# A change to a kernel

A Trainium2 kernel in raw Bass. Each change is traced through the code before it is run; then its result is given, and at the end why.

## The inputs

From the reference program:

~~~python
kernel_name = 'mk_seq_postln_d1_jaxref_r8_f57cc1'
~~~

The reference program's inputs, by name, type and shape:

~~~text
L0_attn_hidden_states: float32 [2, 512, 512]
L0_attn_up_w: float32 [128, 512]
L0_attn_gate_w: float32 [128, 512]
L0_attn_local_point: float32 [128]
L0_attn_local_approx_output: float32 [512, 128]
L0_attn_fuse_weight: float32 [512, 128, 6]
L0_attn_discount_factor: float32 [6]
L0_attn_ffn_gate_w: float32 [1248, 512]
L0_attn_ffn_up_w: float32 [1248, 512]
L0_attn_ffn_down_w: float32 [512, 1248]
L0_ffn_w1: float32 [1376, 512]
L0_ffn_w2: float32 [1376, 512]
L0_ffn_w3: float32 [512, 1376]
~~~

## The kernel

This version passes the check below. Lines that stand in the diff are not repeated here, as marked.

~~~python
from contextlib import ExitStack
import numpy as np
import concourse.bass as bass
from concourse import mybir
F32 = mybir.dt.float32
F32R = mybir.dt.float32r
BF16 = mybir.dt.bfloat16
ALU = mybir.AluOpType
ACT = mybir.ActivationFunctionType
AX_X = mybir.AxisListType.X
P = 128
TOK = 1024
D = 512
DC = D // P
HALF = 512
TT = TOK // P
S = 128
G = 6
F1 = 1248
F2 = 1376
C1 = -(-F1 // P)
C2 = -(-F2 // P)
KEEP_FROM = 5
THD = 2.5
EPS = 1e-5
BLOCK = 64
TINY = 1.1754943508222875e-38
CODE = np.array([-1.0, -0.6961928009986877, -0.5250730514526367, -0.39491748809814453, -0.28444138169288635,
                 -0.18477343022823334, -0.09105003625154495, 0.0, 0.07958029955625534, 0.16093020141124725,
                 0.24611230194568634, 0.33791524171829224, 0.44070982933044434, 0.5626170039176941,
                 0.7229568362236023, 1.0], dtype=np.float32)
BOUND = (CODE[:-1] + CODE[1:]) * np.float32(0.5)
NB = len(BOUND)
STEEP = 2.0 ** 60
def code_rises():
    rises = []
    for k in range(NB):
        r = np.float32(CODE[k + 1] - CODE[k])
        near = (r, np.nextafter(r, np.float32(2)), np.nextafter(r, np.float32(0)))
        rises.append(float([x for x in near if np.float32(CODE[k] + x) == CODE[k + 1]][0]))
    return rises
# ... lines 42 to 95 stand in the diff
            return ctx.enter_context(nc.sbuf_tensor(name, shape, dt))
        def sem(name):
            return ctx.enter_context(nc.semaphore(name))
        x_hi, x_lo = sb("x_hi", [P, DC, TOK], F32R), sb("x_lo", [P, DC, TOK], F32R)
        R = sb("R", [P, TT, D])
        h = sb("h", [P, C2 * TOK])
        w_hi, w_lo = sb("w_hi", [P, 2, 1024], F32R), sb("w_lo", [P, 2, 1024], F32R)
        l_hi, l_lo = sb("l_hi", [P, 2, TOK], F32R), sb("l_lo", [P, 2, TOK], F32R)
        w3T = sb("w3T", [P, C2 * D])
        Q = sb("Q", [P, C2, UW])
        acc = sb("acc", [P, 2, UW])
        NR = 3
        relu = sb("relu", [P, NR, UW], BF16)
        amax, rcp = sb("amax", [P, UNITS, UW // BLOCK]), sb("rcp", [P, UNITS, UW // BLOCK])
        ident = sb("ident", [P, P])
        point_sb, disc, fact = sb("point_sb", [P, 1]), sb("disc", [P, G]), sb("fact", [P, G])
        stats, mv = sb("stats", [P, TT, 6]), sb("mv", [P, TT, 2])
        std = sb("std", [P, 5, TT])
        PS = ctx.enter_context(nc.psum_tensor("PS", [P, 8, 512], F32))
        xT_raw = h[:, 0:DC * TOK].rearrange("p (c t) -> p c t", c=DC)
        up, delta, ta, tb, kept = (h[:, (DC + i) * TOK:(DC + i + 1) * TOK] for i in range(5))
        term_tile = [up, ta, tb, ta, tb, ta, tb]
        def w_raw(j):
            return w3T[:, (j % RAW_SLOTS) * 1024:(j % RAW_SLOTS) * 1024 + 1024]
        def job_shape(j):
            kind, f = JOBS[j]
            if kind in ("pre",):
                return P, 2 * DC * P
            if kind == "fuse":
# ... lines 125 to 133 stand in the diff
        s_R = sem("s_R")
        s_raw = [sem(f"s_raw{i}") for i in range(RAW_SLOTS)]
        s_q = [sem(f"s_q{i}") for i in range(C2)]
        s_out = sem("s_out")
        s_fact = sem("s_fact")
        s_xh, s_xl = sem("s_xh"), sem("s_xl")
        s_whi = sem("s_whi")
        s_wlo = sem("s_wlo")
        s_wlo4 = sem("s_wlo4")
# ... lines 143 to 148 stand in the diff
        s_keep = sem("s_keep")
        s_pair = sem("s_pair")
        s_silu = sem("s_silu")
        s_h = sem("s_h")
        s_l_used = sem("s_l_used")
        s_tile = sem("s_tile")
        s_y = sem("s_y")
        s_st, s_ln, s_sqrt, s_norm = sem("s_st"), sem("s_ln"), sem("s_sqrt"), sem("s_norm")
        s_xtr = sem("s_xtr")
        s_prep = sem("s_prep")
        s_nrm = sem("s_nrm")
        s_relu = sem("s_relu")
        s_step = sem("s_step")
        s_dq = sem("s_dq")
        s_tr = sem("s_tr")
        s_w3tr = sem("s_w3tr")
# ... lines 165 to 175 stand in the diff
            kind, f = JOBS[j - 2]
            if kind == "pre":
                eng.wait_ge(s_pre, 1)
            elif kind in ("in", "nf4in"):
                eng.wait_ge(s_pair, 2 * (f + 1) + (2 * C1 if kind == "nf4in" else 0))
            else:
# ... lines 182 to 194 stand in the diff
                kind, f = JOBS[j]
                if j >= RAW_SLOTS:
                    sp.wait_ge(s_wlo, j - RAW_SLOTS + 1)
                p, n = job_shape(j)
                src = {"pre": lambda: w_pre, "fuse": lambda: w_fuse[f], "in": lambda: w_in[:, f * 1024:f * 1024 + n],
# ... lines 200 to 215 stand in the diff
                load_job(j)
            sp.dma_start(R[:], xN).then_inc(s_R, 16)
            sp.dma_start(ident[:], ident_in).then_inc(s_ident, 16)
            for u in range(2, C2):
                load_unit(u)
            for j in range(RAW_SLOTS, RAW_JOBS):
# ... lines 222 to 229 stand in the diff
            sp.wait_ge(s_out, 16 * TT)
        @block.scalar
        def _(act):
            def copy(dst, src, **kw):
                return nc.scalar.activation(dst, src, ACT.Copy, **kw)
            def step_functions(key):
# ... lines 236 to 247 stand in the diff
                act.wait_ge(s_raw[j % RAW_SLOTS], 16 * (j // RAW_SLOTS + 1))
                wait_w_slot(act, j)
# ... lines 250 to 256 stand in the diff
            def silu(i, layer):
                f, half, g = i // 2, i % 2, i + (layer - 1) * 2 * C1
                p, bank = rows(f, F1 if layer == 1 else F2), 2 * ((i + 1) % 3)
                act.wait_ge(s_pair, g + 1)
                if layer == 2 and i == 0:
# ... lines 262 to 274 stand in the diff
                act.wait_ge(s_t, m + 1)
                if m >= 2:
                    wait_stage2(act, m - 2)
                scale = {} if m == 0 else {"scale": fact[:, m - 1:m]}
                copy(l_hi[:, m % 2, :], term_tile[m], **scale).then_inc(s_lhi, 1)
                step_functions(("term", m))
            split_raw(JOB["in", 0])
            for i in range(2 * C1):
                if i % 2 == 0 and i // 2 + 1 < C1:
                    split_raw(JOB["in", i // 2 + 1])
                step_functions(("pair", 1, i))
                silu(i, 1)
            for f in range(C1):
# ... lines 288 to 296 stand in the diff
                wait_w_slot(act, j)
                copy(w_hi[:, j % 2, 0:2 * DC * m].rearrange("p (c m) -> p c m", m=m),
                     PS[:, 6:8, :].rearrange("p b (c m) -> p (b c) m", m=P)[:, :, 0:m]).then_inc(s_whi, 1)
            split_nf4(0)
            for t in range(TT):
                act.wait_ge(s_xtr, t + 1)
                copy(x_hi[:, :, t * P:(t + 1) * P],
                     PS[:, t % 6, :].rearrange("p (c t) -> p c t", c=DC)).then_inc(s_xh, 1)
            for i in range(2 * C2):
                step_functions(("pair", 2, i))
                silu(i, 2)
# ... lines 308 to 327 stand in the diff
                                     ACT.Sqrt).then_inc(s_sqrt, 1)
        @block.vector
        def _(dve):
            v = nc.vector
            small = [0]
            def link(ins):
                small[0] += 1
# ... lines 335 to 364 stand in the diff
                        v.scalar_tensor_tensor(sum_, step, RISE[k], sum_, ALU.min, ALU.add).then_inc(s_step, 1)
            def gate_times_up(i, layer):
                f, half, g = i // 2, i % 2, i + (layer - 1) * 2 * C1
                p, bank = rows(f, F1 if layer == 1 else F2), 2 * ((i + 1) % 3)
                hv = h[0:p, f * TOK + half * HALF:f * TOK + (half + 1) * HALF]
                dve.wait_ge(s_silu, g + 1)
                v.tensor_tensor(hv, PS[0:p, bank + 1, :], hv, ALU.mult).then_inc(s_h, 1)
            def add_tiles(n0, tiles):
# ... lines 373 to 382 stand in the diff
                for t in tiles:
                    dve.wait_ge(s_st, small[0])
                    ins = v.bn_aggr(mv[:, t, :], stats[:, t, :])
                    ins.then_inc(s_st, 1)
                small[0] += len(tiles)
                dve.wait_ge(s_st, small[0])
                var, root, inv, tmp, tmp2 = (std[:, r, a:b] for r in range(5))
                v.tensor_scalar(var, mv[:, a:b, 1], EPS, None, ALU.add).then_inc(s_ln, 1)
                dve.wait_ge(s_sqrt, sq)
                link(v.reciprocal(inv, root))
                link(v.tensor_tensor(tmp, inv, inv, ALU.mult))
                link(v.tensor_tensor(tmp2, tmp, var, ALU.mult))
                link(v.tensor_scalar(tmp, tmp2, -0.5, 1.5, ALU.mult, ALU.add))
                link(v.tensor_tensor(tmp2, inv, tmp, ALU.mult))
                for t in tiles:
                    v.tensor_scalar(R[:, t, :], R[:, t, :], mv[:, t, 0:1], std[:, 4, t:t + 1], ALU.subtract,
                                    ALU.mult).then_inc(s_norm, 1)
            for c in range(DC):
# ... lines 401 to 406 stand in the diff
            v.tensor_scalar(delta, PS[:, 2:4, :].rearrange("p b n -> p (b n)"), point_sb[:, 0:1], None,
                            ALU.subtract).then_inc(s_pre_read, 1)
            dve.wait_ge(s_pre_read, 1)
            v.scalar_tensor_tensor(kept, delta, THD, delta, ALU.is_le, ALU.mult).then_inc(s_keep, 1)
            dve.wait_ge(s_keep, 1)
            v.scalar_tensor_tensor(kept, delta, -THD, kept, ALU.is_ge, ALU.mult).then_inc(s_keep, 1)
            for m in range(G + 1):
                if m < G:
                    dve.wait_ge(s_t, m + 1)
                    if m >= 2:
                        dve.wait_ge(s_lhi, m)
                    if m + 1 == KEEP_FROM:
                        dve.wait_ge(s_keep, 2)
                    v.tensor_tensor(term_tile[m + 1], term_tile[m], kept if m + 1 == KEEP_FROM else delta,
                                    ALU.mult).then_inc(s_t, 1)
                dve.wait_ge(s_lhi, m + 1)
                if m == 1:
                    dve.wait_ge(s_fact, 1)
                if m >= 2:
                    wait_stage2(dve, m - 2)
                scale = 1.0 if m == 0 else fact[:, m - 1:m]
                v.scalar_tensor_tensor(l_lo[:, m % 2, :], term_tile[m], scale, l_hi[:, m % 2, :].bitcast(F32),
                                       ALU.mult, ALU.subtract).then_inc(s_llo_t, 1)
                add_steps(("term", m))
            dve.wait_ge(s_R, 16)
            add_tiles(0, range(TT))
            for i in range(2 * C1):
                add_steps(("pair", 1, i))
# ... lines 435 to 444 stand in the diff
                wait_w_slot(dve, j)
                n = 2 * DC * m
                v.tensor_tensor(w_lo[:, j % 2, 0:n].rearrange("p (c m) -> p c m", m=m),
                                PS[:, 6:8, :].rearrange("p b (c m) -> p (b c) m", m=P)[:, :, 0:m],
                                w_hi[:, j % 2, 0:n].bitcast(F32).rearrange("p (c m) -> p c m", m=m),
                                ALU.subtract).then_inc(s_wlo4, 1)
            lo_nf4(0)
            for t in range(TT):
                dve.wait_ge(s_xh, DC + t + 1)
                v.tensor_tensor(x_lo[:, :, t * P:(t + 1) * P],
                                PS[:, t % 6, :].rearrange("p (c t) -> p c t", c=DC),
                                x_hi[:, :, t * P:(t + 1) * P].bitcast(F32), ALU.subtract).then_inc(s_xl, 1)
            for i in range(2 * C2):
                add_steps(("pair", 2, i))
# ... lines 459 to 470 stand in the diff
            def scale_units(key):
# ... lines 472 to 488 stand in the diff
                wait_w_slot(pool, j)
# ... lines 490 to 502 stand in the diff
            lo_raw(JOB["in", 0])
            for i in range(2 * C1):
                if i % 2 == 0 and i // 2 + 1 < C1:
                    lo_raw(JOB["in", i // 2 + 1])
                scale_units(("pair", 1, i))
            for f in range(C1):
# ... lines 509 to 533 stand in the diff
                    pe.wait_ge(s_wlo4, JOBS[j][1] + 1)
                else:
                    pe.wait_ge(s_wlo, lo_jobs_raw(j))
            def project(j, kind, half, bank, m):
                wh = w_hi[:, j % 2, 0:2 * DC * m].rearrange("p (g c m) -> p g c m", g=2, c=DC)
                wl = w_lo[:, j % 2, 0:2 * DC * m].rearrange("p (g c m) -> p g c m", g=2, c=DC)
                for c in range(DC):
                    xs = slice(half * HALF, (half + 1) * HALF)
                    last = product(PS[0:m, bank, :], wh[:, kind, c, :], wl[:, kind, c, :], x_hi[:, c, xs],
                                   x_lo[:, c, xs], c == 0, c == DC - 1)
                return last
            def pair(i, layer, job):
                f, half, m = i // 2, i % 2, rows(i // 2, F1 if layer == 1 else F2)
                bank = 2 * ((i + 1) % 3)
                if half == 0:
                    wait_job(job)
                if i >= 3:
                    pe.wait_ge(s_h, i - 2 + (layer - 1) * 2 * C1)
                elif layer == 1:
                    pe.wait_ge(s_y, bank + 2)
                else:
                    pe.wait_ge(s_xl, DC + (4 if i == 0 else TT))
                project(job, 0, half, bank, m)
                last = project(job, 1, half, bank + 1, m)
# ... lines 558 to 582 stand in the diff
                    for c in range(DC):
                        last = t_.transpose(PS[:, 6 + g_, c * P:c * P + m],
                                            Q[0:m, f, g_ * D + c * P:g_ * D + (c + 1) * P], ident[0:m, 0:m])
                last.then_inc(s_tr, 1)
            wait_job(0)
            wh0 = w_hi[:, 0, :].rearrange("p (g c m) -> p g c m", g=2, c=DC)
            wl0 = w_lo[:, 0, :].rearrange("p (g c m) -> p g c m", g=2, c=DC)
            for c in range(DC):
                pe.wait_ge(s_xh, c + 1)
                pe.wait_ge(s_xl, c + 1)
                for kind in range(2):
                    for half in range(2):
                        xs = slice(half * HALF, (half + 1) * HALF)
                        last = product(PS[:, 2 * kind + half, :], wh0[:, kind, c, :], wl0[:, kind, c, :],
                                       x_hi[:, c, xs], x_lo[:, c, xs], c == 0, c == DC - 1)
            last.then_inc(s_pre, 1)
            pe.wait_ge(s_pre_read, 1)
            for m in range(G + 1):
                stage2(("fuse", m), m == 0, m == G)
            for i in range(2 * C1):
                pair(i, 1, JOB["in", i // 2])
            pe.wait_ge(s_h, 2 * C1)
            for f in range(C1):
                stage2(("out", f), f == 0, f == C1 - 1)
            pe.wait_ge(s_ident, 16)
            pe.wait_ge(s_y, 2 * TT)
            transpose_nf4(0)
            for t in range(TT):
                pe.wait_ge(s_norm, t + 1)
                if t >= 6:
                    pe.wait_ge(s_xl, DC + t - 5)
                for c in range(DC):
                    last = t_.transpose(PS[:, t % 6, c * P:(c + 1) * P], R[:, t, c * P:(c + 1) * P], ident[:])
                last.then_inc(s_xtr, 1)
            for i in range(2 * C2):
# ... lines 618 to 640 stand in the diff
    import concourse.bacc as bacc
    from concourse.bass_utils import run_bass_kernel_spmd
    def a(t):
        return np.asarray(t)
    def chunks_in(*ws):
        width = ws[0].shape[0]
        parts = []
        for f in range(-(-width // P)):
            m = min(P, width - f * P)
            both = np.stack([w[f * P:f * P + m].reshape(m, DC, P) for w in ws])
            parts.append(both.transpose(3, 0, 2, 1).reshape(P, 2 * DC * m))
        return np.ascontiguousarray(np.concatenate(parts, axis=1))
    x = a(L0_attn_hidden_states)
    x2 = x.reshape(TOK, D)
    fuse = a(L0_attn_fuse_weight)
    arrays = {
        "xT": np.ascontiguousarray(x2.T.reshape(DC, P, TOK).transpose(1, 0, 2)),
        "xN": np.ascontiguousarray(x2.reshape(TT, P, D).transpose(1, 0, 2)),
        "w_pre": chunks_in(a(L0_attn_up_w), a(L0_attn_gate_w)),
        "w_fuse": np.ascontiguousarray(np.stack([a(L0_attn_local_approx_output).T]
                                                + [fuse[:, :, g].T for g in range(G)])),
        "w_in": chunks_in(a(L0_attn_ffn_gate_w), a(L0_attn_ffn_up_w)),
        "w_out": np.ascontiguousarray(a(L0_attn_ffn_down_w).T),
        "point": a(L0_attn_local_point).reshape(S, 1),
        "discount": a(L0_attn_discount_factor).reshape(1, G),
        "w1": np.ascontiguousarray(a(L0_ffn_w1)),
        "w2": np.ascontiguousarray(a(L0_ffn_w2)),
        "w3": np.ascontiguousarray(a(L0_ffn_w3)).reshape(D // 2, PAIR),
        "ident_in": np.eye(P, dtype=np.float32),
    }
    nc = bacc.Bacc("TRN2", target_bir_lowering=False, num_devices=1)
    args = {name: nc.dram_tensor(name, v.shape, mybir.dt.from_np(v.dtype), kind="ExternalInput").ap()
            for name, v in arrays.items()}
    out = nc.dram_tensor("out", (TOK, D), F32, kind="ExternalOutput").ap()
    build(nc, **args, out=out)
    r = run_bass_kernel_spmd(nc, [arrays], core_ids=[0])
    return r.results[0]["out"].reshape(x.shape)
~~~

## The check

Each version is built for the chip and then run in the instruction-level simulator with its race detector on. The run must end, and the outputs must be finite and agree with the reference within bounds. A version can fail by a data race, a semaphore race, a deadlock, NaN or inf, wrong values, a read of memory that it has not written, or a refusal by the build. The simulator fills memory that was never written with NaN and refuses most reads of bytes that still belong to an earlier tile.

## Change 1, to the kernel above

~~~diff
--- before.py
+++ after.py
@@ -42,54 +42,72 @@
 RISE = code_rises()
 UW = 1024
 PAIR = 2 * F2
-W3_UNITS = [(q, a, min(UW, PAIR - a)) for q in range(2) for a in range(0, PAIR, UW)]
-UNITS = C2 + len(W3_UNITS)
-def unit_shape(u):
-    if u < C2:
-        return u, min(P, F2 - u * P), UW
-    q, a, width = W3_UNITS[u - C2]
-    return 3 * q + a // UW, P, width
+PAIR_BLOCKS = PAIR // BLOCK
+ROW_BLOCKS = PAIR_BLOCKS // 2
+W3_PARTS = 3
+NARROW = ROW_BLOCKS // W3_PARTS
+UNITS = C2 + 2 * W3_PARTS
+def unit_rows(u):
+    return min(P, F2 - u * P) if u < C2 else P
+def unit_width(u):
+    return UW if u < C2 or (u - C2) % W3_PARTS == 2 else 2 * NARROW * BLOCK
+def w3_unit_of(q, c):
+    return C2 + W3_PARTS * q + min(2, (2 * c + 2) // NARROW)
 STEPS = [(u, k) for _, u, k in sorted((NB * u + 1.8 * k, u, k) for u in range(UNITS) for k in range(NB))]
 FIRST = {u: STEPS.index((u, 0)) for u in range(UNITS)}
 LAST = {u: STEPS.index((u, NB - 1)) for u in range(UNITS)}
-PREP = {u: max(0, FIRST[u] - 8) for u in range(UNITS)}
+LEAD = 6
+PREP = {u: max(0, FIRST[u] - LEAD) for u in range(UNITS)}
 PREPS = {s: [u for u in range(UNITS) if PREP[u] == s] for s in range(len(STEPS))}
-TERM_STEPS, PAIR_STEPS, DOWN_STEPS, FFN_STEPS = 3, 4.25, 4, 5
+START_STEPS, TERM_STEPS, PAIR_STEPS, DOWN_STEPS, NORM_STEPS, FFN_STEPS, LAST_STEPS = 8, 3, 4.25, 4, 2, 4, 2.3
+AHEAD = 2
 def deal():
-    done, plan = 0, {}
+    done, plan, most = 0, {}, PREP[C2]
     def give(key, upto):
         nonlocal done
-        upto = min(len(STEPS), max(done, int(upto)))
+        upto = min(most, max(done, int(upto)))
         plan[key] = (done, upto)
         done = upto
+    give("start", START_STEPS)
     for m in range(G + 1):
         give(("term", m), done + TERM_STEPS)
     base = done
     for i in range(2 * C1):
         give(("pair", 1, i), base + PAIR_STEPS * (i + 1))
+    base = done
     for f in range(C1):
-        give(("down", 1, f), done + DOWN_STEPS)
-    give(("norm", 1), max(done, LAST[0] + 1))
+        give(("down", 1, f), base + DOWN_STEPS * (f + 1))
+    give("norm", max(done + NORM_STEPS, LAST[0] + 1))
     base = done
     for i in range(2 * C2):
-        f = i // 2
-        need = LAST[min(f + 1, C2 - 1)] + 1 if i % 2 == 0 else 0
-        most = PREP[C2] if i < 3 else PREP[C2 + 3] if i < 9 else len(STEPS)
-        give(("pair", 2, i), min(max(base + FFN_STEPS * (i + 1), need), most))
-    give(("w3", 0), LAST[C2 + 2] + 1)
-    give(("w3", 1), len(STEPS))
+        need = LAST[min(i // 2 + 1, C2 - 1)] + 1 if i % 2 == 0 else 0
+        most = PREP[C2] if i < 3 else PREP[C2 + W3_PARTS] if i < 9 else len(STEPS)
+        give(("pair", 2, i), max(base + FFN_STEPS * (i + 1), need))
+    give("w3", LAST[w3_unit_of(0, AHEAD - 1)] + 1)
+    base = done
+    for n in range(2 * C2):
+        ahead = min(n + AHEAD, 2 * C2 - 1)
+        give(("down", 2, n), max(base + LAST_STEPS * (n + 1), LAST[w3_unit_of(ahead // C2, ahead % C2)] + 1))
+    assert done == len(STEPS)
     return plan
 PLAN = deal()
 JOBS = ([("pre", 0)] + [("fuse", m) for m in range(G + 1)] + [("in", f) for f in range(C1)]
-        + [("out", f) for f in range(C1)] + [("nf4in", f) for f in range(C2)] + [("nf4out", f) for f in range(C2)])
+        + [("out", f) for f in range(C1)] + [("nf4in", f) for f in range(C2)]
+        + [("nf4out", n) for n in range(2 * C2)])
 JOB = {job: j for j, job in enumerate(JOBS)}
 RAW_JOBS = 1 + (G + 1) + 2 * C1
 RAW_SLOTS = 5
 LHS = {("fuse", m): m for m in range(G + 1)}
 LHS.update({("out", f): G + 1 + f for f in range(C1)})
-LHS.update({("nf4out", f): G + 1 + C1 + f for f in range(C2)})
+LHS.update({("nf4out", n): G + 1 + C1 + n for n in range(2 * C2)})
+LASTS = [G, G + C1, G + C1 + C2, G + C1 + 2 * C2]
+ADD_FIRST = C2
+VECTOR_LO = C2 + 6
 def rows(f, width):
     return min(P, width - f * P)
+def job_rows(job):
+    kind, f = job
+    return P if kind == "fuse" else rows(f, F1) if kind == "out" else rows(f % C2, F2)
 def build(nc, xT, xN, w_pre, w_fuse, w_in, w_out, point, discount, w1, w2, w3, ident_in, out):
     with ExitStack() as ctx:
         def sb(name, shape, dt=F32):
@@ -125,9 +143,7 @@
                 return P, D
             if kind == "in":
                 return P, 2 * DC * rows(f, F1)
-            if kind == "nf4in":
-                return P, 2 * DC * rows(f, F2)
-            return rows(f, F1 if kind == "out" else F2), D
+            return rows(f, F1), D
         s_point = sem("s_point")
         s_ident = sem("s_ident")
         s_x = [sem(f"s_x{c}") for c in range(DC)]
@@ -143,6 +159,7 @@
         s_lhi = sem("s_lhi")
         s_llo_t = sem("s_llo_t")
         s_llo_h = sem("s_llo_h")
+        s_llo_v = sem("s_llo_v")
         s_pre = sem("s_pre")
         s_pre_read = sem("s_pre_read")
         s_t = sem("s_t")
@@ -165,11 +182,10 @@
         s_w3T = sem("s_w3T")
         block = ctx.enter_context(nc.Block())
         def wait_stage2(eng, n):
-            lasts = [G, G + C1, G + C1 + C2]
-            if n in lasts:
-                eng.wait_ge(s_tile, TT * (lasts.index(n) + 1))
+            if n in LASTS:
+                eng.wait_ge(s_tile, TT * (LASTS.index(n) + 1))
             else:
-                eng.wait_ge(s_l_used, n + 1 - sum(1 for x in lasts if x < n))
+                eng.wait_ge(s_l_used, n + 1 - sum(1 for x in LASTS if x < n))
         def wait_w_slot(eng, j):
             if j < 2:
                 return
@@ -182,13 +198,44 @@
                 wait_stage2(eng, LHS[JOBS[j - 2]])
         def lo_jobs_raw(j):
             return sum(1 for kind, _ in JOBS[:j + 1] if kind != "nf4in")
-        def quant_view(u):
-            slot, p, width = unit_shape(u)
-            return Q[0:p, slot, 0:width]
-        def scale_view(t, u):
-            _, p, width = unit_shape(u)
-            n = width // BLOCK
-            return t[0:p, u, 0:n].unsqueeze(2).broadcast_to([p, n, BLOCK])
+        def unit_count(u):
+            return sum(2 if x >= C2 and (x - C2) % W3_PARTS == 2 else 1 for x in range(u + 1))
+        def scaled(u):
+            return 3 * unit_count(u)
+        normalised = quantised = unit_count
+        def w3_tile(q):
+            return Q[:, W3_PARTS * q:W3_PARTS * (q + 1), :].rearrange("p a n -> p (a n)")
+        def unit_read(u):
+            if u < C2:
+                return Q[0:unit_rows(u), u, :]
+            q, a = divmod(u - C2, W3_PARTS)
+            row = ROW_BLOCKS * BLOCK
+            if a < 2:
+                return w3_tile(q)[:, 0:2 * row].rearrange("p (r n) -> p r n", r=2)[
+                    :, :, a * NARROW * BLOCK:(a + 1) * NARROW * BLOCK]
+            return w3_tile(q)[:, BLOCK:BLOCK + 2 * row].rearrange("p (r n) -> p r n", r=2)[
+                :, :, (2 * NARROW - 1) * BLOCK:]
+        def unit_parts(u):
+            p = unit_rows(u)
+            if u < C2:
+                return [(Q[0:p, u, :].rearrange("p (b e) -> p b e", e=BLOCK), 0, UW // BLOCK)]
+            q, a = divmod(u - C2, W3_PARTS)
+            if a < 2:
+                return [(unit_read(u).rearrange("p r (b e) -> p r b e", e=BLOCK), 0, 2 * NARROW)]
+            first = w3_tile(q)[:, 2 * NARROW * BLOCK:3 * NARROW * BLOCK]
+            second = w3_tile(q)[:, PAIR - (NARROW + 1) * BLOCK:PAIR]
+            return [(first.rearrange("p (b e) -> p b e", e=BLOCK), 0, NARROW),
+                    (second.rearrange("p (b e) -> p b e", e=BLOCK), NARROW + 1, NARROW + 1)]
+        def per_block(t, u, b, n):
+            v = t[0:unit_rows(u), u, b:b + n]
+            return v.rearrange("p (r b) -> p r b", r=2) if n == 2 * NARROW else v
+        def spread(t, u, b, n):
+            v, p = per_block(t, u, b, n), unit_rows(u)
+            if n == 2 * NARROW:
+                return v.unsqueeze(3).broadcast_to([p, 2, NARROW, BLOCK])
+            return v.unsqueeze(2).broadcast_to([p, n, BLOCK])
+        def out_bank(q, t):
+            return t // 2 if q == 0 else (4, 5, 0, 1)[t // 2]
         @block.sync
         def _(sp):
             def load_job(j):
@@ -200,16 +247,15 @@
                        "out": lambda: w_out[f * P:f * P + p, :]}[kind]()
                 sp.dma_start(w_raw(j)[0:p, 0:n], src).then_inc(s_raw[j % RAW_SLOTS], 16)
             def load_unit(u):
-                _, p, _ = unit_shape(u)
+                p = unit_rows(u)
                 sp.dma_start(Q[0:p, u, 0:D], w1[u * P:u * P + p, :]).then_inc(s_q[u], 16)
                 sp.dma_start(Q[0:p, u, D:2 * D], w2[u * P:u * P + p, :]).then_inc(s_q[u], 16)
             load_job(0)
             for c in range(DC):
                 sp.dma_start(xT_raw[:, c, :], xT[:, c, :]).then_inc(s_x[c], 16)
-                if c == 0:
-                    load_unit(0)
-                    sp.dma_start(point_sb[:], point).then_inc(s_point, 16)
-                    sp.dma_start(disc[:], discount.broadcast_to([P, G])).then_inc(s_point, 16)
+            sp.dma_start(point_sb[:], point).then_inc(s_point, 16)
+            sp.dma_start(disc[:], discount.broadcast_to([P, G])).then_inc(s_point, 16)
+            load_unit(0)
             load_job(1)
             load_unit(1)
             for j in range(2, RAW_SLOTS):
@@ -222,8 +268,7 @@
                 load_job(j)
             for q in range(2):
                 sp.wait_ge(s_tr, 3 * q + 3)
-                sp.dma_start(Q[:, 3 * q:3 * q + 3, :].rearrange("p a n -> p (a n)")[:, 0:PAIR],
-                             w3[q * P:(q + 1) * P, :]).then_inc(s_q[3 * q], 16)
+                sp.dma_start(w3_tile(q)[:, 0:PAIR], w3[q * P:(q + 1) * P, :]).then_inc(s_q[3 * q], 16)
             for t in range(TT):
                 sp.wait_ge(s_norm, TT + t + 1)
                 sp.dma_start(out[t * P:(t + 1) * P, :], R[:, t, :]).then_inc(s_out, 16)
@@ -236,12 +281,17 @@
                 a, b = PLAN[key]
                 for s in range(a, b):
                     u, k = STEPS[s]
-                    _, p, width = unit_shape(u)
+                    p, width = unit_rows(u), unit_width(u)
                     if k == 0:
-                        act.wait_ge(s_nrm, u + 1)
+                        act.wait_ge(s_nrm, normalised(u))
+                        if u >= C2 and (u - C2) % W3_PARTS == 2:
+                            act.wait_ge(s_dq, quantised(u - 2))
                     if s >= NR:
                         act.wait_ge(s_step, s - NR + 1)
-                    nc.scalar.activation(relu[0:p, s % NR, 0:width], quant_view(u), ACT.Relu, scale=STEEP,
+                    dst = relu[0:p, s % NR, 0:width]
+                    if u >= C2:
+                        dst = dst.rearrange("p (r n) -> p r n", r=2)
+                    nc.scalar.activation(dst, unit_read(u), ACT.Relu, scale=STEEP,
                                          bias=float(-BOUND[k]) * STEEP).then_inc(s_relu, 1)
             def split_raw(j):
                 p, n = job_shape(j)
@@ -250,7 +300,7 @@
                 copy(w_hi[0:p, j % 2, 0:n], w_raw(j)[0:p, 0:n]).then_inc(s_whi, 1)
             def split_h(job):
                 kind, f = job
-                p, n = rows(f, F1 if kind == "out" else F2), LHS[job]
+                f, p, n = f % C2, job_rows(job), LHS[job]
                 act.wait_ge(s_h, 2 * (f + 1) + (2 * C1 if kind == "nf4out" else 0))
                 wait_stage2(act, n - 2)
                 copy(l_hi[0:p, n % 2, :], h[0:p, f * TOK:(f + 1) * TOK]).then_inc(s_lhi, 1)
@@ -262,13 +312,14 @@
                     act.wait_ge(s_llo_h, C1)
                 nc.scalar.activation(h[0:p, f * TOK + half * HALF:f * TOK + (half + 1) * HALF], PS[0:p, bank, :],
                                      ACT.Silu).then_inc(s_silu, 1)
-            act.wait_ge(s_point, 32)
-            nc.scalar.activation(fact[:], disc[:], ACT.Exp, scale=-1.0).then_inc(s_fact, 1)
             for c in range(DC):
                 act.wait_ge(s_x[c], 16)
                 copy(x_hi[:, c, :], xT_raw[:, c, :]).then_inc(s_xh, 1)
                 if c == 0:
                     split_raw(0)
+            act.wait_ge(s_point, 32)
+            nc.scalar.activation(fact[:], disc[:], ACT.Exp, scale=-1.0).then_inc(s_fact, 1)
+            step_functions("start")
             act.wait_ge(s_fact, 1)
             for m in range(G + 1):
                 split_raw(JOB["fuse", m])
@@ -288,9 +339,9 @@
                 split_raw(JOB["out", f])
                 split_h(("out", f))
                 step_functions(("down", 1, f))
-            step_functions(("norm", 1))
             act.wait_ge(s_ln, 1)
             nc.scalar.activation(std[:, 1, :], std[:, 0, :], ACT.Sqrt).then_inc(s_sqrt, 1)
+            step_functions("norm")
             def split_nf4(f):
                 j, m = JOB["nf4in", f], rows(f, F2)
                 act.wait_ge(s_tr, f + 1)
@@ -308,20 +359,25 @@
                 if i % 2 == 0 and i // 2 + 1 < C2:
                     split_nf4(i // 2 + 1)
             act.wait_ge(s_wlo, RAW_JOBS)
-            for q in range(2):
-                step_functions(("w3", q))
-                for c in range(C2):
-                    m, n = rows(c, F2), q * C2 + c
-                    act.wait_ge(s_w3tr, n + 1)
-                    dst = w3T[0:m, c * D + q * 2 * P:c * D + (q + 1) * 2 * P].rearrange("p (j r) -> p r j", r=2)
-                    copy(dst, PS[0:m, 6 + n % 2, 0:2 * P].rearrange("p (r j) -> p r j", r=2)).then_inc(s_w3T, 1)
-            for c in range(C2):
-                j, p = JOB["nf4out", c], rows(c, F2)
-                if c == 0:
-                    act.wait_ge(s_w3T, 2 * C2)
+            step_functions("w3")
+            def fetch_w3(n):
+                q, c = divmod(n, C2)
+                m = rows(c, F2)
+                act.wait_ge(s_w3tr, n + 1)
+                dst = w3T[0:m, c * D + q * 2 * P:c * D + (q + 1) * 2 * P].rearrange("p (j r) -> p r j", r=2)
+                copy(dst, PS[0:m, 6 + n % 2, 0:2 * P].rearrange("p (r j) -> p r j", r=2)).then_inc(s_w3T, 1)
+            for n in range(AHEAD):
+                fetch_w3(n)
+            for n in range(2 * C2):
+                j, p, (q, c) = JOB["nf4out", n], job_rows(("nf4out", n)), divmod(n, C2)
+                step_functions(("down", 2, n))
+                if n + AHEAD < 2 * C2:
+                    fetch_w3(n + AHEAD)
+                act.wait_ge(s_w3T, n + 1)
                 wait_w_slot(act, j)
-                copy(w_hi[0:p, j % 2, 0:D], w3T[0:p, c * D:(c + 1) * D]).then_inc(s_whi, 1)
-                split_h(("nf4out", c))
+                copy(w_hi[0:p, j % 2, 0:2 * P],
+                     w3T[0:p, c * D + q * 2 * P:c * D + (q + 1) * 2 * P]).then_inc(s_whi, 1)
+                split_h(("nf4out", n))
             for b in range(2):
                 act.wait_ge(s_ln, 2 + b)
                 nc.scalar.activation(std[:, 1, 4 * b:4 * b + 4], std[:, 0, 4 * b:4 * b + 4],
@@ -335,30 +391,31 @@
                 ins.then_inc(s_st, 1)
                 dve.wait_ge(s_st, small[0])
             def scales(u):
-                slot, p, width = unit_shape(u)
-                n = width // BLOCK
-                if u < C2:
-                    dve.wait_ge(s_q[u], 32)
-                else:
-                    dve.wait_ge(s_q[3 * W3_UNITS[u - C2][0]], 48)
-                v.tensor_reduce(amax[0:p, u, 0:n], quant_view(u).rearrange("p (b e) -> p b e", e=BLOCK), AX_X,
-                                ALU.max, apply_absolute_value=True).then_inc(s_prep, 1)
-                dve.wait_ge(s_prep, 3 * u + 1)
-                v.tensor_scalar(rcp[0:p, u, 0:n], amax[0:p, u, 0:n], TINY, None, ALU.max).then_inc(s_prep, 1)
-                dve.wait_ge(s_prep, 3 * u + 2)
-                v.reciprocal(rcp[0:p, u, 0:n], rcp[0:p, u, 0:n]).then_inc(s_prep, 1)
+                p, done = unit_rows(u), scaled(u - 1)
+                dve.wait_ge(s_q[u if u < C2 else W3_PARTS * ((u - C2) // W3_PARTS)], 32 if u < C2 else 48)
+                parts = unit_parts(u)
+                for blocks, b, n in parts:
+                    v.tensor_reduce(per_block(amax, u, b, n), blocks, AX_X, ALU.max,
+                                    apply_absolute_value=True).then_inc(s_prep, 1)
+                for i, (_, b, n) in enumerate(parts):
+                    dve.wait_ge(s_prep, done + i + 1)
+                    v.tensor_scalar(rcp[0:p, u, b:b + n], amax[0:p, u, b:b + n], TINY, None,
+                                    ALU.max).then_inc(s_prep, 1)
+                for i, (_, b, n) in enumerate(parts):
+                    dve.wait_ge(s_prep, done + len(parts) + i + 1)
+                    v.reciprocal(rcp[0:p, u, b:b + n], rcp[0:p, u, b:b + n]).then_inc(s_prep, 1)
             def add_steps(key):
                 a, b = PLAN[key]
                 for s in range(a, b):
                     for u in PREPS[s]:
                         scales(u)
                     u, k = STEPS[s]
-                    _, p, width = unit_shape(u)
+                    p, width = unit_rows(u), unit_width(u)
                     sum_, step = acc[0:p, u % 2, 0:width], relu[0:p, s % NR, 0:width]
                     dve.wait_ge(s_relu, s + 1)
                     if k == 0:
                         if u >= 2:
-                            dve.wait_ge(s_dq, u - 1)
+                            dve.wait_ge(s_dq, quantised(u - 2))
                         v.tensor_scalar(sum_, step, RISE[0], float(CODE[0]), ALU.min, ALU.add).then_inc(s_step, 1)
                     else:
                         dve.wait_ge(s_step, STEPS.index((u, k - 1)) + 1)
@@ -373,10 +430,10 @@
                 for t in tiles:
                     dve.wait_ge(s_tile, n0 + t + 1)
                     v.tensor_tensor(R[:, t, :], PS[:, t, :], R[:, t, :], ALU.add).then_inc(s_y, 1)
-            def layernorm(n0, y0, sq, tiles):
+            def layernorm(n0, added, sq, tiles):
                 a, b = tiles[0], tiles[-1] + 1
                 for t in tiles:
-                    dve.wait_ge(s_y, y0 + t + 1)
+                    dve.wait_ge(s_y, added[t])
                     ins = v.bn_stats(stats[:, t, :], R[:, t, :])
                     small[0] += 1
                     ins.then_inc(s_st, 1)
@@ -401,6 +458,7 @@
                 dve.wait_ge(s_xh, c + 1)
                 v.tensor_tensor(x_lo[:, c, :], xT_raw[:, c, :], x_hi[:, c, :].bitcast(F32),
                                 ALU.subtract).then_inc(s_xl, 1)
+            add_steps("start")
             dve.wait_ge(s_point, 32)
             dve.wait_ge(s_pre, 1)
             v.tensor_copy(up, PS[:, 0:2, :].rearrange("p b n -> p (b n)")).then_inc(s_t, 1)
@@ -435,10 +493,10 @@
                 gate_times_up(i, 1)
             for f in range(C1):
                 add_steps(("down", 1, f))
-            add_steps(("norm", 1))
             dve.wait_ge(s_y, TT)
             add_tiles(TT, range(TT))
-            layernorm(0, TT, 1, range(TT))
+            layernorm(0, [TT + t + 1 for t in range(TT)], 1, range(TT))
+            add_steps("norm")
             def lo_nf4(f):
                 j, m = JOB["nf4in", f], rows(f, F2)
                 dve.wait_ge(s_whi, j + 1)
@@ -459,12 +517,28 @@
                 gate_times_up(i, 2)
                 if i % 2 == 0 and i // 2 + 1 < C2:
                     lo_nf4(i // 2 + 1)
-            for q in range(2):
-                add_steps(("w3", q))
+            add_steps("w3")
+            def add_columns(q, b):
+                cols = slice(q * 2 * P, (q + 1) * 2 * P)
+                dve.wait_ge(s_tile, TT * (2 + q) + 2 * b + 2)
+                rv = R[:, 2 * b:2 * b + 2, cols]
+                v.tensor_tensor(rv, PS[:, out_bank(q, 2 * b), :].rearrange("p (t n) -> p t n", t=2), rv,
+                                ALU.add).then_inc(s_y, 1)
+            for n in range(2 * C2):
+                add_steps(("down", 2, n))
+                if n == ADD_FIRST:
+                    for b in range(TT // 2):
+                        add_columns(0, b)
+                if n >= VECTOR_LO:
+                    c, l, p = n % C2, LHS["nf4out", n], job_rows(("nf4out", n))
+                    dve.wait_ge(s_lhi, l + 1)
+                    wait_stage2(dve, l - 2)
+                    v.tensor_tensor(l_lo[0:p, l % 2, :], h[0:p, c * TOK:(c + 1) * TOK],
+                                    l_hi[0:p, l % 2, :].bitcast(F32), ALU.subtract).then_inc(s_llo_v, 1)
             for b in range(2):
-                tiles = range(4 * b, 4 * b + 4)
-                add_tiles(2 * TT, tiles)
-                layernorm(TT, 2 * TT, 2 + b, tiles)
+                for i in range(2):
+                    add_columns(1, 2 * b + i)
+                layernorm(TT, [2 * TT + TT // 2 + t // 2 + 1 for t in range(TT)], 2 + b, range(4 * b, 4 * b + 4))
         @block.gpsimd
         def _(pool):
             g = nc.gpsimd
@@ -472,17 +546,17 @@
                 a, b = PLAN[key]
                 for s in range(a, b):
                     for u in PREPS[s]:
-                        _, p, width = unit_shape(u)
-                        pool.wait_ge(s_prep, 3 * u + 3)
-                        q = quant_view(u).rearrange("p (b e) -> p b e", e=BLOCK)
-                        g.tensor_tensor(q, q, scale_view(rcp, u), ALU.mult).then_inc(s_nrm, 1)
+                        pool.wait_ge(s_prep, scaled(u))
+                        for blocks, b0, n in unit_parts(u):
+                            g.tensor_tensor(blocks, blocks, spread(rcp, u, b0, n), ALU.mult).then_inc(s_nrm, 1)
                     u, k = STEPS[s]
                     if k == NB - 1:
-                        _, p, width = unit_shape(u)
                         pool.wait_ge(s_step, s + 1)
-                        g.tensor_tensor(quant_view(u).rearrange("p (b e) -> p b e", e=BLOCK),
-                                        acc[0:p, u % 2, 0:width].rearrange("p (b e) -> p b e", e=BLOCK),
-                                        scale_view(amax, u), ALU.mult).then_inc(s_dq, 1)
+                        for blocks, b0, n in unit_parts(u):
+                            codes = acc[0:unit_rows(u), u % 2, b0 * BLOCK:(b0 + n) * BLOCK]
+                            codes = (codes.rearrange("p (r b e) -> p r b e", r=2, e=BLOCK) if n == 2 * NARROW
+                                     else codes.rearrange("p (b e) -> p b e", e=BLOCK))
+                            g.tensor_tensor(blocks, codes, spread(amax, u, b0, n), ALU.mult).then_inc(s_dq, 1)
             def lo_raw(j):
                 p, n = job_shape(j)
                 pool.wait_ge(s_whi, j + 1)
@@ -490,13 +564,13 @@
                 g.tensor_tensor(w_lo[0:p, j % 2, 0:n], w_raw(j)[0:p, 0:n], w_hi[0:p, j % 2, 0:n].bitcast(F32),
                                 ALU.subtract).then_inc(s_wlo, 1)
             def lo_h(job):
-                kind, f = job
-                p, n = rows(f, F1 if kind == "out" else F2), LHS[job]
+                f, p, n = job[1] % C2, job_rows(job), LHS[job]
                 pool.wait_ge(s_lhi, n + 1)
                 wait_stage2(pool, n - 2)
                 g.tensor_tensor(l_lo[0:p, n % 2, :], h[0:p, f * TOK:(f + 1) * TOK],
                                 l_hi[0:p, n % 2, :].bitcast(F32), ALU.subtract).then_inc(s_llo_h, 1)
             lo_raw(0)
+            scale_units("start")
             for m in range(G + 1):
                 lo_raw(JOB["fuse", m])
                 scale_units(("term", m))
@@ -509,25 +583,26 @@
                 lo_raw(JOB["out", f])
                 lo_h(("out", f))
                 scale_units(("down", 1, f))
-            scale_units(("norm", 1))
+            scale_units("norm")
             for i in range(2 * C2):
                 scale_units(("pair", 2, i))
-            for q in range(2):
-                scale_units(("w3", q))
-            for c in range(C2):
-                j, p = JOB["nf4out", c], rows(c, F2)
+            scale_units("w3")
+            for n in range(2 * C2):
+                j, p, (q, c) = JOB["nf4out", n], job_rows(("nf4out", n)), divmod(n, C2)
+                scale_units(("down", 2, n))
                 pool.wait_ge(s_whi, j + 1)
                 wait_w_slot(pool, j)
-                g.tensor_tensor(w_lo[0:p, j % 2, 0:D], w3T[0:p, c * D:(c + 1) * D],
-                                w_hi[0:p, j % 2, 0:D].bitcast(F32), ALU.subtract).then_inc(s_wlo, 1)
-                lo_h(("nf4out", c))
+                g.tensor_tensor(w_lo[0:p, j % 2, 0:2 * P], w3T[0:p, c * D + q * 2 * P:c * D + (q + 1) * 2 * P],
+                                w_hi[0:p, j % 2, 0:2 * P].bitcast(F32), ALU.subtract).then_inc(s_wlo, 1)
+                if n < VECTOR_LO:
+                    lo_h(("nf4out", n))
         @block.tensor
         def _(pe):
             t_ = nc.tensor
-            def product(dst, a_hi, a_lo, b_hi, b_lo, start, stop):
-                t_.matmul(dst, a_hi, b_hi, start=start, stop=False)
-                t_.matmul(dst, a_hi, b_lo, start=False, stop=False)
-                return t_.matmul(dst, a_lo, b_hi, start=False, stop=stop)
+            def product(dst, a_hi, a_lo, b_hi, b_lo, start, stop, shared=False):
+                t_.matmul(dst, a_hi, b_hi, start=start, stop=False, skip_group_check=shared)
+                t_.matmul(dst, a_hi, b_lo, start=False, stop=False, skip_group_check=shared)
+                return t_.matmul(dst, a_lo, b_hi, start=False, stop=stop, skip_group_check=shared)
             def wait_job(j):
                 pe.wait_ge(s_whi, j + 1)
                 if JOBS[j][0] == "nf4in":
@@ -558,25 +633,33 @@
                 last.then_inc(s_pair, 1)
             def stage2(job, first, last_chunk):
                 kind, f = job
-                j, n = JOB[job], LHS[job]
-                p = P if kind == "fuse" else rows(f, F1 if kind == "out" else F2)
+                j, n, p = JOB[job], LHS[job], job_rows(job)
+                width = 2 * P if kind == "nf4out" else D
                 wait_job(j)
                 pe.wait_ge(s_lhi, n + 1)
                 if kind == "fuse":
                     pe.wait_ge(s_llo_t, n + 1)
+                elif kind == "nf4out" and f >= VECTOR_LO:
+                    pe.wait_ge(s_llo_v, f - VECTOR_LO + 1)
                 else:
                     pe.wait_ge(s_llo_h, n - G)
                 for t in range(TT):
                     ts = slice(t * P, (t + 1) * P)
-                    last = product(PS[:, t, :], l_hi[0:p, n % 2, ts], l_lo[0:p, n % 2, ts], w_hi[0:p, j % 2, 0:D],
-                                   w_lo[0:p, j % 2, 0:D], first, last_chunk)
+                    dst, start = PS[:, t, :], first
+                    if kind == "nf4out":
+                        if first and f >= C2 and t >= 4 and t % 2 == 0:
+                            pe.wait_ge(s_y, 2 * TT + t // 2 - 1)
+                        dst = PS[:, out_bank(f // C2, t), (t % 2) * width:(t % 2 + 1) * width]
+                        start = first and t % 2 == 0
+                    last = product(dst, l_hi[0:p, n % 2, ts], l_lo[0:p, n % 2, ts], w_hi[0:p, j % 2, 0:width],
+                                   w_lo[0:p, j % 2, 0:width], start, last_chunk, kind == "nf4out")
                     if last_chunk:
                         last.then_inc(s_tile, 1)
                     elif t == TT - 1:
                         last.then_inc(s_l_used, 1)
             def transpose_nf4(f):
                 m = rows(f, F2)
-                pe.wait_ge(s_dq, f + 1)
+                pe.wait_ge(s_dq, quantised(f))
                 if f >= 1:
                     pe.wait_ge(s_wlo4, f)
                 for g_ in range(2):
@@ -618,23 +701,25 @@
                 pair(i, 2, JOB["nf4in", i // 2])
                 if i % 2 == 0 and i // 2 + 1 < C2:
                     transpose_nf4(i // 2 + 1)
-            for q in range(2):
-                pe.wait_ge(s_dq, C2 + 3 * (q + 1))
-                tile = Q[:, 3 * q:3 * q + 3, :].rearrange("p a n -> p (a n)")
-                for c in range(C2):
-                    m, n = rows(c, F2), q * C2 + c
-                    if n >= 2:
-                        pe.wait_ge(s_w3T, n - 1)
-                    else:
-                        pe.wait_ge(s_wlo4, C2)
-                    for r in range(2):
-                        last = t_.transpose(PS[0:m, 6 + n % 2, r * P:(r + 1) * P],
-                                            tile[:, r * F2 + c * P:r * F2 + c * P + m], ident[:])
-                    last.then_inc(s_w3tr, 1)
+            def transpose_w3(n):
+                q, c = divmod(n, C2)
+                m = rows(c, F2)
+                pe.wait_ge(s_dq, quantised(w3_unit_of(q, c)))
+                if n >= 2:
+                    pe.wait_ge(s_w3T, n - 1)
+                else:
+                    pe.wait_ge(s_wlo4, C2)
+                for r in range(2):
+                    last = t_.transpose(PS[0:m, 6 + n % 2, r * P:(r + 1) * P],
+                                        w3_tile(q)[:, r * F2 + c * P:r * F2 + c * P + m], ident[:])
+                last.then_inc(s_w3tr, 1)
+            for n in range(AHEAD):
+                transpose_w3(n)
             pe.wait_ge(s_h, 2 * C1 + 2 * C2)
-            pe.wait_ge(s_w3T, 2 * C2)
-            for c in range(C2):
-                stage2(("nf4out", c), c == 0, c == C2 - 1)
+            for n in range(2 * C2):
+                if n + AHEAD < 2 * C2:
+                    transpose_w3(n + AHEAD)
+                stage2(("nf4out", n), n % C2 == 0, n % C2 == C2 - 1)
 def kernel(L0_attn_hidden_states, L0_attn_up_w, L0_attn_gate_w, L0_attn_local_point, L0_attn_local_approx_output,
            L0_attn_fuse_weight, L0_attn_discount_factor, L0_attn_ffn_gate_w, L0_attn_ffn_up_w, L0_attn_ffn_down_w,
            L0_ffn_w1, L0_ffn_w2, L0_ffn_w3):
~~~

### Trace

1. Hunks in order.
 - Constants and `deal()`: units are re-cut (`W3_PARTS`, `NARROW`), `LEAD = 6`, new keys `"start"`, `"norm"`, `"w3"`, `("down",2,n)`. JOBS gets 22 `nf4out` jobs, `LASTS` four entries.
 - Semaphores: `s_llo_v` is added, and `wait_stage2` uses `LASTS`.
 - Views: `unit_read`, `unit_parts`, `per_block`, `spread`, `out_bank`.
 - Sync: the first DMAs are reordered.
 - Scalar: Relu on two-row views, extra `s_dq` wait, `fetch_w3` interleaved with `nf4out` copies.
 - Vector: scales per part, `add_columns`, `l_lo` for n ≥ 17, `norm` steps after layernorm.
 - GpSimd: per-part multiplies, `nf4out` over 22 jobs.
 - Tensor: `transpose_w3` ahead by two, 256-wide stage 2, two token tiles per PSUM bank.

2. Unit geometry. PAIR = 2752, so 43 blocks; ROW_BLOCKS = 21, NARROW = 7, UNITS = 17. Part 0 covers blocks 0–6 and 21–27, part 1 covers 7–13 and 28–34. Part 2's `unit_parts` gives 896..1344 (blocks 14–20) and 2240..2752 (35–42). All 43 are covered once. Part 2's `unit_read` starts at 64+832 = 896 and takes 512 twice: blocks 14–21 and 35–42. Block 21 is an extra read belonging to part 0.

3. Is block 21 read while GpSimd rewrites it? Scalar does `act.wait_ge(s_dq, quantised(u - 2))`. For u = 13 that is unit_count(11) = 12; for u = 16 it is 16. Each equals the count after part 0 is dequantised, and nothing writes block 21 later. Its code lands in acc block 7, which part 2 (b0 = 0 with n = 7, b0 = 8 with n = 8) never uses. The value is finite.

4. Can that wait lock up? Keys are 15u + 1.8k, so LAST[11] has key 190.2 and FIRST[13] key 195. PREP[13] is six steps before FIRST[13] and needs only `s_q` and Vector work. GpSimd reaches LAST[11] before FIRST[13] on its queue.

5. `s_prep` counts. Unit 13 has two parts: base `scaled(12)` = 39, reduces 40–41, maxima 42–43, reciprocals 44–45. Waits are 40, 41, then 42, 43; GpSimd waits 45 = `scaled(13)`. Only Vector increments it. `s_nrm` and `s_dq` come only from GpSimd, with 2 for a third part, which `unit_count` matches.

6. Shapes. For n = 14, `[p,2,7,64]` has three free dims, and the rcp operand has steps 7, 1, 0: three as well, within the 3-D layout. The reduce writes `[p,2,7]`. Parts with n = 7, 8 or 16 never match `2 * NARROW`. Amax index 7 of part 2 is neither written nor read.

7. Plan. FIRST[u] = 15u − 6 for u ≥ 1, so PREP[11] = 153 and PREP[14] = 198. Start 8, terms 29, layer-one pairs 114, down 154 capped to 153; norm is empty; pairs 0–2 stay at 153; pair 3 goes to 169, pair 8 to 189, pair 21 to 241. Down 2 finishes 255 and the assert holds with LAST[16].

8. Does step 153 at pair 3 wait on a load that needs pair 3? The load needs `s_tr` 3, from `transpose_nf4(2)` after `pair(2)`. That wants `s_dq` of unit 2 (long done) and `s_wlo4` 2, from Vector's trip i = 0. No. Step 198 falls in trip i = 11 (201): `s_tr` 6 comes after `pair(8)`, which needs `s_h` 6 past layer one. Also earlier.

9. Start. Vector's `scales(0)` waits 32 on `s_q[0]`, loaded after the x chunks with no wait on Sync. Unit 1's PREP is step 3, and its load follows `load_job(1)`, which also has no wait. Eight steps reach neither FIRST[1] = 9 nor any LAST. Tensor's pre pass depends on `lo_raw(0)`, which GpSimd issues before `scale_units("start")`.

10. w3 readiness. Chunk c needs row-1 relative blocks up to 2c+2: c = 2 gives 6, part 0; c = 3 gives 8, part 1; c = 10 gives part 2, plus block 21 in row 0, already done. `w3_unit_of` agrees. At n = 10 the plan covers ahead = 12, the unit `transpose_w3(12)` waits for.

11. Bank 6/7 reuse: `pe.wait_ge(s_w3T, n - 1)` means fetch n−2 is finished, and parity separates the banks. The first two wait `s_wlo4` 11. `w3T` overlays the raw slots; Scalar first waits `s_wlo` RAW_JOBS.

12. The down 2 cycle. Scalar at n: steps(n), fetch n+2, copy, `split_h`. Fetch n+2 needs `transpose_w3(n+2)`, which sits after stage n−1 on Tensor. Stage n−1 needs the copies and l_lo of n−1, all earlier on their queues. GpSimd dequantises for n before waiting on `s_whi`. The order is finite.

13. Left operands. LHS runs 17..38, LASTS = [6,16,27,38]. For n = 0, n−2 = 15 gives `s_l_used` 15; for LHS 29, 27 gives `s_tile` 24; for LHS 30, 28 gives 29−3 = 26. `s_llo_h` wait is n−6, which is 11 for job 0 (ten earlier plus one). From job 17 Tensor waits `s_llo_v` 1..5, and Vector itself waits `s_lhi` l+1 and stage l−2 before the l_lo slot. The slot's earlier GpSimd write was consumed by that stage.

14. Two groups in one bank. `start = first and t % 2 == 0`: the even tile's first matmul clears the whole 2 KiB bank's bits, and the odd tile, disjoint 256 columns, starts without the flag. The Trainium skill's PSUM page names exactly this idiom: later groups with disjoint columns find clear bits and overwrite. The even start never recurs after the odd tile begins in that pass. `skip_group_check=shared` covers all three matmuls.

15. Bank reuse for q = 1. t = 0..3 go to banks 4 and 5, free after `s_h`. At t = 4, bank 0 needs `s_y` 17; at t = 6, bank 1 needs 18. Sixteen earlier adds plus `add_columns(0,0)` and `(0,1)` make these exact. Each add waits `s_tile` 16+2b+2, so both halves of bank b are complete. Does Vector reach n = 11 before Tensor needs it? Its steps need Scalar's trip 11, which needs only stages up to 9; then it waits stage 10. Tensor gets through stage 10 without those adds. No deadlock.

16. Tail. q = 1 waits `s_tile` 24+2b+2; `s_y` reaches 21..24, and `added` is 21 + t//2. Column order: `q*2P` in `w3T` matches `cols` in R. Layernorm of tiles 0–3 follows the two adds they need. `layernorm` before `add_steps("norm")` matches Scalar's Sqrt before its norm steps.

17. Weighing: no fault was found. The riskiest access is the odd tile's unflagged first matmul beside reused banks, closed by `start = first and t % 2 == 0` and `pe.wait_ge(s_y, 2 * TT + t // 2 - 1)`. Next is block 21, closed by the `s_dq` wait. The forecast is a pass; some risk remains in how the builder takes the new views.

Verdict before the run: it passes the check (chance of passing: 82 in 100).

### Result

The version passed the check.

## Why change 1 passed

A near version deadlocked:

~~~text
DeadlockException: Deadlock detected!
simulate(): machine quiescent with 23 timeline(s) still parked — deadlock:
  core 0 I-134: parked on SemWait { wait: SyncWait { sync_type: semaphore, id: 154, ant_name: Some("s_tr"), wait_mode: sem_ge_imm, wait_value: Some(3), wait_reg: None }, receive_overhead_ns: 0 }
  core 0 I-1777: parked on SemWait { wait: SyncWait { sync_type: semaphore, id: 112, ant_name: Some("s_q0"), wait_mode: sem_ge_imm, wait_value: Some(48), wait_reg: None }, receive_overhead_ns: 7 }
[cut]
~~~

From that version to this one:

~~~diff
--- before.py
+++ after.py
@@ -63,8 +63,8 @@
 AHEAD = 2
 def deal():
-    done, plan = 0, {}
+    done, plan, most = 0, {}, PREP[C2]
     def give(key, upto):
         nonlocal done
-        upto = min(len(STEPS), max(done, int(upto)))
+        upto = min(most, max(done, int(upto)))
         plan[key] = (done, upto)
         done = upto
@@ -83,5 +83,5 @@
         need = LAST[min(i // 2 + 1, C2 - 1)] + 1 if i % 2 == 0 else 0
         most = PREP[C2] if i < 3 else PREP[C2 + W3_PARTS] if i < 9 else len(STEPS)
-        give(("pair", 2, i), min(max(base + FFN_STEPS * (i + 1), need), most))
+        give(("pair", 2, i), max(base + FFN_STEPS * (i + 1), need))
     give("w3", LAST[w3_unit_of(0, AHEAD - 1)] + 1)
     base = done
~~~

The riskiest place is the schedule of quantisation steps. `FIRST[11]` is 159, so `PREP[11]` is 153: whoever deals step 153 makes Vector run `scales(11)`, which waits for `s_q[0]` at 48. That count needs the w3 load, which Sync issues only after `s_tr` reaches 3, and `transpose_nf4(2)` comes after layer two's `pair(2)`.

Start, terms, pairs and down add up to 8 + 21 + 85 + 40 = 154. The line `upto = min(most, max(done, int(upto)))`, with `most` first set to `PREP[C2]`, stops dealing at 153, so step 153 falls to layer two's trip 3, after `transpose_nf4(2)` can run.

The near version capped at `len(STEPS)`, so `("down", 1, 9)` held steps 150 to 153. Vector then waited for w3 before the layernorm that layer two needs. The message fits: I-134 waits for `s_tr` at 3 (likely Sync) and I-1777 for `s_q0` at 48 (likely Vector's `scales(11)`). A later cap on pair trips could not take those steps back. The rule is a circular wait, read from the code and confirmed by the message.

The earlier kernel had no such cap either, but dealt only 21 + 85 + 40 = 146 steps before layer two, below its `PREP[11]` of 151.

The trace in hindsight. Steps 7 and 8 decided it: the cap at 153, then `transpose_nf4(2)` reachable before Vector's trip 3. The near run confirms that cycle when the cap is absent.

Step 15 is false in "Its steps need Scalar's trip 11, which needs only stages up to 9". Down 2 reaches 255 at n = 6, so trip 11 deals no steps. Scalar's trip 11 also holds `fetch_w3(13)`, whose transpose follows stage 10 on Tensor. Its finding stands: Vector's adds at n = 11 need stage 10, which does not need them.

The pass settles, for the simulator, the doubt about the builder taking the new views; on a chip they are not run.

To carry over. When a change deals more work into earlier phases of a static schedule, add up the dealt steps and compare the total with the first step whose preparation waits for a load that only a later phase releases.
